# A change to a kernel

A Trainium2 kernel in Tile for eight cores. Each change is traced through the code before it is run; then its result is given, and at the end why.

## The inputs

From the reference program:

~~~python
kernel_name = 'mk_seq_preln_d1_jaxref_r8_61f6dc'
_drawn_inputs = setup_float32
def setup_float32(seed: int=0):
    np.random.seed(seed)
    _w = jnp.asarray
    def _L0_attn_setup():
        import jax, jax.numpy as jnp
        import numpy as np
        N_HEADS = 16
        HEAD_DIM = 64
        ROPE_THETA = 10000.0
        EPS = 1e-06
        def _rmsnorm(x, w):
            rms = jnp.sqrt(jnp.mean(jnp.square(x), axis=-1, keepdims=True) + EPS)
            return x / rms * w
        def _rope(x, cos, sin):
            x1, x2 = jnp.split(x, 2, axis=-1)
            return jnp.concatenate([x1 * cos - x2 * sin, x1 * sin + x2 * cos], axis=-1)
        key = jax.random.key(0)
        ks = jax.random.split(key, 3)
        B, T, C = (2, 256, 128)
        x = jax.random.normal(ks[0], (B, T, C), dtype=jnp.float32)
        wqkv = jax.random.normal(ks[1], (3 * N_HEADS * HEAD_DIM, C), dtype=jnp.float32) * C ** (-0.5)
        wo = jax.random.normal(ks[2], (C, N_HEADS * HEAD_DIM), dtype=jnp.float32) * (N_HEADS * HEAD_DIM) ** (-0.5)
        q_norm_w = jnp.ones((HEAD_DIM,), dtype=jnp.float32)
        k_norm_w = jnp.ones((HEAD_DIM,), dtype=jnp.float32)
        return {'x': x, 'wqkv': wqkv, 'wo': wo, 'q_norm_w': q_norm_w, 'k_norm_w': k_norm_w}
    _L0_attn_in = _L0_attn_setup()
    def _L0_ffn_setup():
        import math
        import jax, jax.numpy as jnp
        import numpy as np
        NUM_EXPERTS = 16
        TOP_K = 2
        CAPACITY_FACTOR = 1.25
        key = jax.random.key(0)
        k1, k2, k3, k4 = jax.random.split(key, 4)
        d, dff, E = (128, 512, NUM_EXPERTS)
        x = jax.random.normal(k1, (4, 256, d), dtype=jnp.float32)
        router_w = jax.random.normal(k2, (E, d), dtype=jnp.float32) * d ** (-0.5)
        router_b = jnp.zeros((E,), dtype=jnp.float32)
        w1 = jax.random.normal(k3, (E, d, dff), dtype=jnp.float32) * 0.02
        b1 = jnp.zeros((E, dff), dtype=jnp.float32)
        w2 = jax.random.normal(k4, (E, dff, d), dtype=jnp.float32) * 0.02
        b2 = jnp.zeros((E, d), dtype=jnp.float32)
        return {'x': x, 'router_w': router_w, 'router_b': router_b, 'w1': w1, 'b1': b1, 'w2': w2, 'b2': b2}
    _L0_ffn_in = _L0_ffn_setup()
    _d = {'L0_attn_x': _L0_attn_in['x'], 'L0_attn_wqkv': _L0_attn_in['wqkv'], 'L0_attn_wo': _L0_attn_in['wo'], 'L0_attn_q_norm_w': _L0_attn_in['q_norm_w'], 'L0_attn_k_norm_w': _L0_attn_in['k_norm_w'], 'L0_ffn_router_w': _L0_ffn_in['router_w'], 'L0_ffn_router_b': _L0_ffn_in['router_b'], 'L0_ffn_w1': _L0_ffn_in['w1'], 'L0_ffn_b1': _L0_ffn_in['b1'], 'L0_ffn_w2': _L0_ffn_in['w2'], 'L0_ffn_b2': _L0_ffn_in['b2']}
    _x0 = _d['L0_attn_x']
    _d['L0_attn_x'] = jax.random.normal(jax.random.fold_in(jax.random.key(0), 1), (8, 512, 128), dtype=_x0.dtype)
    del _x0
    return _d
def setup_float32(seed=0):
    import zlib
    import numpy as np
    out = dict(_drawn_inputs(seed))
    spreads = {'L0_attn_q_norm_w': (1.0, 0.2),
     'L0_attn_k_norm_w': (1.0, 0.2),
     'L0_ffn_router_b': (0.0, 0.294),
     'L0_ffn_b1': (0.0, 0.455),
     'L0_ffn_b2': (0.0, 0.1)}
    factors = {}
    for name, (base, spread) in spreads.items():
        noise = np.random.default_rng([zlib.crc32(name.encode()), seed]).standard_normal(out[name].shape)
        drawn = base * np.exp(spread * noise) if base else spread * noise
        out[name] = jnp.asarray(drawn.astype(out[name].dtype))
    for name, factor in factors.items():
        out[name] = (out[name] * factor).astype(out[name].dtype)
    return out
def setup_inputs():
    return {k: jnp.asarray(v).astype(jnp.bfloat16) for k, v in setup_float32(0).items()}
~~~

## The kernel

This version passes the check below. Parts that the changes do not touch are left out, as marked.

~~~python
import numpy as np
import ml_dtypes
import concourse.bass as bass
import concourse.tile as tile
from concourse import mybir
BF = mybir.dt.bfloat16
F32 = mybir.dt.float32
I32 = mybir.dt.int32
ALU = mybir.AluOpType
ACTF = mybir.ActivationFunctionType
AX = mybir.AxisListType
T, C, H, D, E, F = 512, 128, 16, 64, 16, 512
NT = T // 128
CAP = 640
LIMIT = 60.0
def input_shard_spec():
    return {"L0_attn_x": (("core_a", "core_b", "hbm"), None, None)}
def _consts():
    p = np.arange(128)
    ident = np.eye(128)
    blk = (p[:, None] // 32 == p[None, :] // 32) / 64.0
    tri = (p[None, :] >= p[:, None]).astype(np.float64)
    su = (p[:, None] < p[None, :]).astype(np.float64)
# ... lines 24 to 38 stand in the diff
    x, wqkv, wo = ins["L0_attn_x"], ins["L0_attn_wqkv"], ins["L0_attn_wo"]
    qw, kw = ins["L0_attn_q_norm_w"], ins["L0_attn_k_norm_w"]
    rw, rb = ins["L0_ffn_router_w"], ins["L0_ffn_router_b"]
    w1, b1, w2, b2 = ins["L0_ffn_w1"], ins["L0_ffn_b1"], ins["L0_ffn_w2"], ins["L0_ffn_b2"]
    out = outs[0]
    cb_d = nc.inline_tensor(_consts(), name="kconst_bf")
    rm_d = nc.inline_tensor(np.tril(np.ones((8, 8), np.float32), -1), name="kconst_rank")
    fc_d = nc.inline_tensor(_fconsts(), name="kconst_f32")
    from contextlib import ExitStack
    ET = mybir.EngineType
    with ExitStack() as st:
        cp = st.enter_context(tc.sbuf_pool(name="const", bufs=1))
        wks = ExitStack()
        wk = wks.enter_context(tc.sbuf_pool(name="work", bufs=2))
        st.enter_context(tc.manual_schedule(engines={ET.PE, ET.Activation, ET.DVE, ET.Pool}))
        ps = ExitStack()
        ps_s = ps.enter_context(tc.psum_pool(name="ps_s", bufs=2))
        ps_o = ps.enter_context(tc.psum_pool(name="ps_o", bufs=1))
        ps_m = ps.enter_context(tc.psum_pool(name="ps_m", bufs=2))
        V, S, P, X = nc.vector, nc.scalar, nc.gpsimd, nc.tensor
        zt = cp.tile([128, 512], BF, name="zt")
        V.memset(zt[:], 0.0)
        def warm(n):
            pw = ps_m.tile([128, 512], F32, name="m")
            for _ in range(n):
                X.matmul(pw[:], zt[:, 0:128], zt[:], start=True, stop=True)
        warm(8)
        xs = cp.tile([128, NT, C], BF, name="xs")
        nc.sync.dma_start(out=xs[:], in_=x.rearrange("b (p j) c -> p (b j) c", j=NT))
        wrow = cp.tile([4, 32], BF, name="wrow")
        S.dma_start(out=wrow[0:2, :], in_=qw.rearrange("(h i) -> h i", h=2))
        S.dma_start(out=wrow[2:4, :], in_=kw.rearrange("(h i) -> h i", h=2))
        S.preload_act_table_set("natural_log_exp_and_others")
        cb = cp.tile([128, 648], BF, name="cb")
        nc.sync.dma_start(out=cb[:], in_=cb_d[:, 0:648])
        wqk = cp.tile([128, 4, 2, 2, C], BF, name="wqk")
        def load_qk(g):
            for n in range(2):
                for h in range(2):
                    src = wqkv[1024 * n + 256 * g:1024 * n + 256 * g + 256, :].rearrange("(j h i) c -> h j i c", j=4, h=2)[h]
                    nc.sync.dma_start(out=wqk[:, g, n, h, :], in_=src)
        load_qk(0)
        cs = cp.tile([128, 1024], BF, name="cs")
        nc.sync.dma_start(out=cs[:], in_=cb_d[:, 648:648 + 1024])
        wvs = cp.tile([128, 8, C], BF, name="wvs")
        nc.sync.dma_start(out=wvs[:], in_=wqkv[2048:3072, :].rearrange("(n p) c -> p n c", p=128))
        for g in range(1, 4):
            load_qk(g)
        wosb = cp.tile([128, 8, 128], BF, name="wosb")
# ... lines 88 to 102 stand in the diff
        w2sb = cp.tile([128, E, 4, C], BF, name="w2sb")
        for q in range(4):
            nc.sync.dma_start(out=w1sb[:, 4 * q:4 * q + 4], in_=w1.rearrange("e d f -> d e f")[:, 4 * q:4 * q + 4])
            nc.sync.dma_start(out=w2sb[:, 4 * q:4 * q + 4], in_=w2.rearrange("e (k p) d -> p e k d", p=128)[:, 4 * q:4 * q + 4])
        ident, blk, tri, su, ones = (cb[:, 128 * i:128 * i + 128] for i in range(5))
        cos, sin = cs[:, 0:512], cs[:, 512:1024]
        pid = nc.gpsimd.partition_id()
        rmask = cp.tile([128, 8], F32, name="rmask")
        nc.gpsimd.dma_start(out=rmask[:], in_=rm_d[bass.ds(pid, 1), :].broadcast_to([128, 8]))
        va = cp.tile([128, NT, H, 65], BF, name="va")
        P.memset(va[:, :, :, 64:65], 1.0)
        st6 = wk.tile([128, NT, 6], F32, name="l1st")
        mv = wk.tile([128, NT, 2], F32, name="l1mv")
        rs = wk.tile([128, NT], F32, name="l1rs")
        for t in range(NT):
            V.bn_stats(out=st6[:, t, :], in_=xs[:, t, :])
        for t in range(NT):
            V.bn_aggr(out=mv[:, t, :], in_=st6[:, t, :])
        S.activation(out=rs[:], in_=mv[:, :, 1], func=ACTF.Ln, bias=1e-5)
        S.activation(out=rs[:], in_=rs[:], func=ACTF.Exp, scale=-0.5)
        wexp = cp.tile([4, 4, 32], BF, name="wexp")
        V.tensor_copy(wexp[:], wrow[:].unsqueeze(1).broadcast_to([4, 4, 32]))
        wf = cp.tile([128, 4], F32, name="wf")
        pr = ps_m.tile([128, 4], F32, name="m")
        X.matmul(pr[:], wexp[:].rearrange("k j i -> k (j i)"), ident[0:4, 0:4], start=True, stop=True)
        xn = cp.tile([128, NT, C], BF, name="xn")
        for t in range(NT):
            (V if t < 3 else P).tensor_scalar(out=xn[:, t, :], in0=xs[:, t, :], scalar1=mv[:, t, 0:1], scalar2=rs[:, t:t + 1], op0=ALU.subtract, op1=ALU.mult)
        S.copy(wf[:], pr[:])
        tab = cp.tile([128, 4, 2, 512], BF, name="tab")
        def table(eng, i):
            tr, hf = ((cos, 0), (sin, 1), (sin, 0), (cos, 1))[i]
            for n in range(2):
                eng.tensor_scalar(out=tab[:, i, n, :], in0=tr, scalar1=wf[:, 2 * n + hf:2 * n + hf + 1], scalar2=0.125 if n == 0 else 1.0, op0=ALU.mult, op1=ALU.mult)
        wqT = cp.tile([128, 4, 2, 2, 128], BF, name="wqT")
        def trans_qk(g, evac):
            pw = ps_m.tile([128, 512], BF, name="m")
            for n in range(4):
                X.transpose(pw[:, 128 * n:128 * n + 128], wqk[:, g, n // 2, n % 2, :], ident)
            evac(wqT[:, g].rearrange("c n h m -> c (n h m)"), pw[:])
        xT = cp.tile([128, T], BF, name="xT")
        pt = ps_m.tile([128, 512], BF, name="m")
        for t in range(NT):
            X.transpose(pt[:, 128 * t:128 * t + 128], xn[:, t, :], ident)
        V.tensor_copy(xT[:].rearrange("c (p j) -> c j p", j=NT), pt[:].rearrange("c (j p) -> c j p", j=NT))
        trans_qk(0, S.copy)
        table(P, 1)
# ... lines 150 to 153 left out
        def trans_v(b, evac):
            pw = ps_m.tile([128, 512], BF, name="m")
            for n in range(4):
                X.transpose(pw[:, 128 * n:128 * n + 128], wvs[:, 4 * b + n, :], ident)
            evac(wvT[:, 512 * b:512 * b + 512], pw[:])
        def v_proj(t, b, evac):
            pv = ps_m.tile([128, 512], F32, name="m")
            X.matmul(pv[:], xT[:, 128 * t:128 * t + 128], wvT[:, 512 * b:512 * b + 512], start=True, stop=True)
            evac(va[:, t, 8 * b:8 * b + 8, 0:64], pv[:].rearrange("p (h d) -> p h d", d=64))
        woT = cp.tile([128, 8, 128], BF, name="woT")
        rwT = cp.tile([128, 16], BF, name="rwT")
        b1T = cp.tile([128, 64], F32, name="b1T")
        def trans_wo(b, evac):
            pw = ps_m.tile([128, 512], BF, name="m")
            for n in range(4):
                X.transpose(pw[:, 128 * n:128 * n + 128], wosb[:, 4 * b + n, :], ident)
            evac(woT[:, 4 * b:4 * b + 4].rearrange("c n e -> c (n e)"), pw[:])
        def trans_small():
            pr = ps_m.tile([128, 16], BF, name="m")
            X.transpose(pr[:], rwsb[:], ident[0:16, 0:16])
            V.tensor_copy(rwT[:], pr[:])
            pr = ps_m.tile([128, 64], BF, name="m")
            X.transpose(pr[:], b1sb[:], ident[0:64, 0:64])
            V.tensor_copy(b1T[:], pr[:])
        oT = cp.tile([128, 8, T], BF, name="oT")
# ... lines 179 to 181 left out
        G = [dict() for _ in range(4)]
        def proj(g, hf, evq, evk):
            d = G[g]
            qkx = d["qk%d" % hf] = wk.tile([128, 2, 512], BF, name="qk%d" % hf)
            for n, ev in enumerate((evq, evk)):
                pq = ps_m.tile([128, 512], F32, name="m")
                X.matmul(pq[:], wqT[:, g, n, hf, :], xT[:], start=True, stop=True)
                ev(qkx[:, n, :], pq[:])
# ... lines 190 to 193 left out
        def rope(g):
# ... lines 195 to 197 left out
            P.tensor_mul(tb[:], B[:], tab[:, 1])
# ... lines 199 to 206 left out
        def ln(g, n):
# ... lines 208 to 210 left out
            S.activation(out=d["ln"][:, n, :], in_=d["p%d" % n][:], func=ACTF.Ln, bias=1e-6)
        def rstd(g):
            d = G[g]
            d["rr"] = wk.tile([128, 2, 512], BF, name="rr")
            S.activation(out=d["rr"][:], in_=d["ln"][:], func=ACTF.Exp, scale=-0.5)
# ... lines 216 to 219 left out
        def fin_b(g, eng):
            ta, tb, td, te = G[g]["t"]
            eng.tensor_sub(ta[:], ta[:], tb[:])
# ... lines 223 to 227 left out
        def scores(g, j):
# ... lines 229 to 232 left out
            w = T - 128 * j
            sp = [ps_s.tile([128, 2, 512], F32, name="s") for _ in range(2)]
            for hf, R in enumerate((RBa, RAa)):
                for h in range(4):
                    b = 32 * h
                    X.matmul(sp[h // 2][:, h % 2, 0:w], R[b:b + 32, g, 1, 128 * j:128 * j + 128], R[b:b + 32, g, 0, 128 * j:T], start=hf == 0, stop=hf == 1, tile_position=(b, 0))
            for hp in range(2):
                S.activation(out=pT[:, 2 * hp:2 * hp + 2, offs[j]:offs[j] + w], in_=sp[hp][:, :, 0:w], func=ACTF.Exp)
        def sel(g, j):
            v = G[g]["pT"][:, :, offs[j]:offs[j] + 128]
            P.affine_select(out=v, in_=v, pattern=[[0, 4], [1, 128]], compare_op=ALU.is_ge, fill=0.0, base=0, channel_multiplier=-1)
# ... lines 244 to 254 left out
        def norm(g, ip):
# ... lines 256 to 259 left out
            V.tensor_mul(d["ob"][:, 2 * ip:2 * ip + 2], pov[:, :, :, 0:64], rd[:].unsqueeze(3).broadcast_to([128, 2, 4, 64]))
        def pvt(g, ip, last=False):
            d = G[g]
            pt = ps_m.tile([128, 2, 256], BF, name="m")
            for i in range(2):
                for n in range(2):
                    X.transpose(pt[:, n, 128 * i:128 * i + 128], d["ob"][:, 2 * ip + i, 2 * n:2 * n + 2, :].rearrange("p h d -> p (h d)"), ident)
            V.tensor_copy(oT[:, 2 * g:2 * g + 2, 256 * ip:256 * ip + 256], pt[:])
        vc, sc = V.tensor_copy, S.copy
        def proj2(g, hf, pool, nm, evac):
# ... lines 270 to 274 left out
            evac(qkx[:], pq[:])
        def v_pair(t, b, evac):
# ... lines 277 to 279 left out
            evac(va[:, t:t + 2, 8 * b:8 * b + 8, 0:64], pv[:].rearrange("p t (h d) -> p t h d", d=64))
        d = G[0]
        proj2(0, 0, ps_s, "s", sc)
        proj2(0, 1, ps_s, "s", vc)
        trans_qk(1, sc)
        square(0, 0)
        d["sq1"] = wk.tile([128, 2, 512], BF, name="sq1")
        S.activation(out=d["sq1"][:], in_=d["qk1"][:], func=ACTF.Square)
        rope(0)
        warm(3)
        trans_v(0, sc)
# ... lines 291 to 298 left out
        proj2(1, 0, ps_o, "o", sc)
        proj(1, 1, sc, sc)
        square(1, 0)
        square(1, 1)
        trans_qk(2, sc)
        warm(6)
        def wo_part(lo, hi, px, stop=False):
            for t in range(NT):
                for n in range(lo, hi):
                    X.matmul(px[:, t, :], oT[:, n, t:T:NT], woT[:, n, :], start=n == 0 and t == 0, stop=stop and t == NT - 1 and n == hi - 1)
        am = cp.tile([4, 1], BF, name="am")
        V.tensor_reduce(out=am[:], in_=wrow[:], op=ALU.max, axis=AX.X, apply_absolute_value=True)
        pam = ps_m.tile([1, 4], F32, name="m")
        X.matmul(pam[:], am[:], ident[0:4, 0:4], start=True, stop=True)
# ... lines 313 to 315 left out
        V.reduce_max(out=bq[:], in_=amx[:].rearrange("o (n h) -> o n h", n=2), axis=AX.X)
# ... lines 317 to 319 left out
        V.tensor_scalar(out=flag[:], in0=bd2[:], scalar1=LIMIT / 8.0, scalar2=None, op0=ALU.is_gt)
        px = None
        for g in range(4):
            n, m, p = g + 1, g + 2, g - 1
            scores(g, 0)
            if n < 4:
# ... lines 326 to 330 left out
                fin_b(n, P)
# ... lines 332 to 338 left out
            else:
                v_pair(0, 0, sc)
            if g == 3:
                trans_small()
                unsafe = nc.values_load(flag[:], engines=(ET.PE, ET.Activation, ET.DVE, ET.Pool, ET.SP), min_val=0, max_val=1)
# ... lines 344 to 354 left out
            else:
                v_pair(2, 0, sc)
            if g == 1:
                trans_qk(3, vc)
            scores(g, 2)
            if m < 4:
                proj(m, 0, sc, vc)
# ... lines 362 to 366 left out
            if g == 1:
                trans_v(1, sc)
            if g == 2:
                v_proj(0, 1, sc)
                v_proj(1, 1, vc)
                trans_wo(0, sc)
            if g == 3:
# ... lines 374 to 377 left out
                px = ps_m.tile([128, NT, C], F32, name="m")
# ... lines 379 to 381 left out
            if m < 4:
                proj(m, 1, sc, vc)
                square(m, 1)
            if g == 2:
                v_proj(2, 1, sc)
                v_proj(3, 1, vc)
                trans_wo(1, sc)
# ... lines 389 to 397 left out
        x2 = cp.tile([128, NT, C], F32, name="x2")
        st6 = wk.tile([128, NT, 6], F32, name="l2st")
        mv = wk.tile([128, NT, 2], F32, name="l2mv")
        rs = wk.tile([128, NT], F32, name="l2rs")
# ... lines 402 to 404 left out
        with tc.If(unsafe > 0, preferred_fallthrough_block=False):
            fM = fk.tile([128, 896], F32, name="fM")
            P.memset(fM[:], 0.0)
            P.affine_select(out=fM[:], in_=fM[:], pattern=[[-1, 896]], compare_op=ALU.is_ge, fill=-1e30, base=384, channel_multiplier=1)
            with tc.For_i(0, 4, 1) as gi:
                Rg = fk.tile([128, 2, 2, 512], BF, name="fR")
                V.tensor_copy(Rg[:, 0], RAa[:, bass.ds(gi, 1)].rearrange("p g n t -> p (g n) t"))
                V.tensor_copy(Rg[:, 1], RBa[:, bass.ds(gi, 1)].rearrange("p g n t -> p (g n) t"))
                vg = fk.tile([128, NT, 4, 65], BF, name="fv")
                for j in range(NT):
                    V.tensor_copy(vg[:, j], va[:, j, bass.ds(gi * 4, 4), :])
                fob = fk.tile([128, 4, 4, 64], BF, name="ob")
                with tc.For_i(0, 4, 1) as qi:
                    Rq = fk.tile([128, 2, 128], BF, name="fq")
                    V.tensor_copy(Rq[:], Rg[:, :, 0, bass.ds(qi * 128, 128)])
                    for h in range(4):
# ... lines 421 to 425 left out
                        V.tensor_add(sb[:], sp[:, 0, :], fM[:, bass.ds(384 - qi * 128, 512)])
                        nm = fk.tile([128, 1], F32, name="fm")
                        V.reduce_max(out=nm[:], in_=sb[:], axis=AX.X)
                        V.tensor_scalar(out=nm[:], in0=nm[:], scalar1=-1.0, scalar2=None, op0=ALU.mult)
                        pb_ = fk.tile([128, 512], BF, name="fp")
                        S.activation(out=pb_[:], in_=sb[:], func=ACTF.Exp, bias=nm[:])
                        ptp = ps_o.tile([128, 512], BF, name="o")
                        for j in range(NT):
                            X.transpose(ptp[:, 128 * j:128 * j + 128], pb_[:, 128 * j:128 * j + 128], ident)
# ... lines 435 to 441 left out
                        V.tensor_scalar(out=fob[:, bass.ds(qi, 1), h].rearrange("p q d -> p (q d)"), in0=po[:, 0, 0:64], scalar1=rd[:], scalar2=None, op0=ALU.mult)
                for ip in range(2):
                    pt = ps_o.tile([128, 2, 256], BF, name="o")
                    for i in range(2):
                        for n in range(2):
                            X.transpose(pt[:, n, 128 * i:128 * i + 128], fob[:, 2 * ip + i, 2 * n:2 * n + 2, :].rearrange("p h d -> p (h d)"), ident)
                    V.tensor_copy(oT[:, bass.ds(gi * 2, 2), 256 * ip:256 * ip + 256], pt[:])
            wo_part(0, 8, px, True)
        fks.close()
        V.tensor_add(x2[:], px[:], xs[:])
        for t in range(NT):
            V.bn_stats(out=st6[:, t, :], in_=x2[:, t, :])
        for t in range(NT):
            V.bn_aggr(out=mv[:, t, :], in_=st6[:, t, :])
        S.activation(out=rs[:], in_=mv[:, :, 1], func=ACTF.Ln, bias=1e-5)
        S.activation(out=rs[:], in_=rs[:], func=ACTF.Exp, scale=-0.5)
        S.preload_act_table_set("gelu_and_others")
        warm(7)
        xc = cp.tile([128, NT, C], F32, name="xc")
        xh = cp.tile([128, NT, C], BF, name="xh")
        xl = cp.tile([128, NT, C], BF, name="xl")
        V.tensor_sub(xc[:], x2[:], mv[:, :, 0:1].broadcast_to([128, NT, C]))
# ... lines 464 to 476 stand in the diff
        hp = st.enter_context(tc.sbuf_pool(name="hp", bufs=2))
        ps_h = st.enter_context(tc.psum_pool(name="ps_h", bufs=3))
# ... lines 479 to 485 stand in the diff
            ph = ps_h.tile([128, 512], F32, name="h")
            X.matmul(ph[:], w1sb[:, e, 128 * k:128 * k + 128], x2T[:], start=True, stop=True)
            S.activation(out=HT[e][:, k, :], in_=ph[:], func=ACTF.Gelu, bias=b1T[:, 4 * e + k:4 * e + k + 1])
        def down(e, t):
            if t == 0:
# ... lines 491 to 608 stand in the diff
            V.reduce_sum(out=off[:], in_=cm[:].rearrange("p r e -> p e r"), axis=AX.X)
            gpos = mp.tile([128, NT, E], F32, name="gpos")
            V.tensor_add(gpos[:], pos[:], off[:].unsqueeze(1).broadcast_to([128, NT, E]))
            V.scalar_tensor_tensor(out=gt[:], in0=gpos[:], scalar=float(CAP), in1=pm[:], op0=ALU.is_lt, op1=ALU.mult)
            ks = mp.tile([128, NT], F32, name="ks")
            V.reduce_sum(out=ks[:], in_=gt[:], axis=AX.X)
            V.scalar_tensor_tensor(out=ks[:], in0=den[:], scalar=1e-9, in1=ks[:], op0=ALU.mult, op1=ALU.add)
            V.reciprocal(ks[:], ks[:])
            V.tensor_mul(gt[:], gt[:], ks[:].unsqueeze(2).broadcast_to([128, NT, E]))
            V.tensor_copy(gtb[:], gt[:])
        def bias2():
            gT = mp.tile([16, T], BF, name="gT")
            pg = ps_r.tile([16, T], BF, name="r")
            for t in range(NT):
                X.transpose(pg[:, 128 * t:128 * t + 128], gtb[:, t, :], ident)
            V.tensor_copy(gT[:], pg[:])
            for t in range(NT):
# ... lines 626 to 733 stand in the diff
                for k in range(4):
                    X.matmul(ph[:, k, :], w1sb[:, bass.ds(ev, 1), 128 * k:128 * k + 128].rearrange("p e f -> p (e f)"), xob[:], start=True, stop=True)
                Ho = mp.tile([128, 4, 128], BF, name="Ho")
                for k in range(4):
                    S.activation(out=Ho[:, k, :], in_=ph[:, k, :], func=ACTF.Gelu, bias=bc[:, k:k + 1])
                py = ps_y.tile([128, C], F32, name="y")
                for k in range(4):
                    X.matmul(py[:], Ho[:, k, :], w2sb[:, bass.ds(ev, 1), k, :].rearrange("p e c -> p (e c)"), start=k == 0, stop=k == 3)
                Yo = mp.tile([128, C], BF, name="Yo")
                V.tensor_scalar(out=Yo[:], in0=py[:], scalar1=xo[:, 128:129], scalar2=None, op0=ALU.mult)
                pa = ps_h.tile([128, NT, C], F32, name="h")
                for t in range(NT):
                    X.matmul(pa[:, t, :], GTo[:, 128 * t:128 * t + 128], Yo[:], start=True, stop=True)
                V.tensor_add(acc[:], acc[:], pa[:])
        V.tensor_add(ob_[:], acc[:], pcm[:])
        every = mp.tile([128, 8, NT * C], BF, name="every")
        with tc.collective(replica_groups=[list(range(8))], shared_outs=[every[:]], sems=1) as cc:
            (recv,) = cc.sems
            inc = cc.remote_dma_broadcast_einops(every[:], ob_[:].rearrange("p t c -> p (t c)"), remote_sem=recv, repeat="R p f -> S p R f")
            cc.wait_inc(recv, inc, acquire=[every[:]])
# ... lines 754 to 756 left out
~~~

## The check

Each version is built for the chip and then run in the instruction-level simulator with its race detector on. The run must end, and the outputs must be finite and agree with the reference within bounds. A version can fail by a data race, a semaphore race, a deadlock, NaN or inf, wrong values, a read of memory that it has not written, or a refusal by the build. The simulator fills memory that was never written with NaN and refuses most reads of bytes that still belong to an earlier tile. Tile gives a tile its slot at its first write; tiles of one tag take their slots in the order in which the code first writes them, while other ready work may be reordered; a deadlock over slots is found when the kernel is built.

## Change 1, to the kernel above

~~~diff
--- before.py
+++ after.py
@@ -24,15 +24,19 @@
     ones = np.ones((128, 128))
     ind = (p[:, None] // 32 == np.arange(4)[None, :]) / 64.0
     pad = np.zeros((128, 4))
-    io = np.broadcast_to(1.0 + p[None, :], (128, 128))
+    io = np.broadcast_to(np.repeat(np.where(p < BS, 1.0 + p, -5.0), 4)[None, :], (128, 512))
     inv = 1.0 / 10000.0 ** (np.arange(0, 64, 2, dtype=np.float32) / 64)
     fr = np.arange(T, dtype=np.float32)[None, :] * inv[p % 32][:, None]
     allc = np.concatenate([ident, blk, tri, su, ones, ind, pad, np.cos(fr), np.sin(fr), io], 1)
     return allc.astype(ml_dtypes.bfloat16)
-ND, NOV = 3, 7
+ND = 2
+BS = 128
+NI = 2
+NTH = 512 // BS - 1
+NOV = 1024 // (BS + 1)
 def _fconsts():
     p = np.arange(128)
-    thr = np.where(p[:, None] < ND, 1e9, np.array([[128.0, 256.0, 384.0]]))
+    thr = np.where(p[:, None] < ND, 1e9, BS * np.arange(1.0, NTH + 1)[None, :])
     return np.concatenate([thr, np.broadcast_to(np.arange(NOV)[None, :], (128, NOV)), p[:, None]], 1).astype(np.float32)
 def kernel(tc: tile.TileContext, ins: dict, outs: list) -> None:
     nc = tc.nc
@@ -88,15 +92,15 @@
         nc.sync.dma_start(out=wosb[:], in_=wo.rearrange("c (n e) -> c n e", e=128))
         b1sb = cp.tile([64, 128], BF, name="b1sb")
         nc.sync.dma_start(out=b1sb[:], in_=b1.rearrange("e (k f) -> (e k) f", f=128))
-        fc = cp.tile([128, 4 + NOV], F32, name="fc")
+        fc = cp.tile([128, NTH + NOV + 1], F32, name="fc")
         nc.sync.dma_start(out=fc[:], in_=fc_d[:, :])
-        io = cp.tile([128, 128], BF, name="io")
-        nc.sync.dma_start(out=io[:], in_=cb_d[:, 1672:1800])
-        thr3, i7, icol = fc[:, 0:3], fc[:, 3:3 + NOV], fc[:, 3 + NOV:4 + NOV]
+        io = cp.tile([128, 512], BF, name="io")
+        nc.sync.dma_start(out=io[:], in_=cb_d[:, 1672:2184])
+        thr, iov, icol = fc[:, 0:NTH], fc[:, NTH:NTH + NOV], fc[:, NTH + NOV:NTH + NOV + 1]
         rwsb = cp.tile([16, C], BF, name="rwsb")
         nc.sync.dma_start(out=rwsb[:], in_=rw[:, :])
-        rbs = cp.tile([1, E], BF, name="rbs")
-        nc.sync.dma_start(out=rbs[:], in_=rb.rearrange("(o e) -> o e", o=1))
+        rbs = cp.tile([128, E], BF, name="rbs")
+        nc.sync.dma_start(out=rbs[:], in_=rb.rearrange("(o e) -> o e", o=1).broadcast_to([128, E]))
         b2sb = cp.tile([16, 128], BF, name="b2sb")
         nc.sync.dma_start(out=b2sb[:], in_=b2[:, :])
         w1sb = cp.tile([128, E, F], BF, name="w1sb")
@@ -464,13 +468,13 @@
         rsb = rs[:].unsqueeze(2).broadcast_to([128, NT, C])
         for u in (0, 2):
             V.tensor_mul(xh[:, u:u + 2], xc[:, u:u + 2], rsb[:, u:u + 2])
-        P.tensor_mul(xc[:], xc[:], rsb)
+        for t in range(NT):
+            V.scalar_tensor_tensor(out=xl[:, t], in0=xc[:, t], scalar=rs[:, t:t + 1], in1=xh[:, t], op0=ALU.mult, op1=ALU.subtract)
         x2T = cp.tile([128, T], BF, name="x2T")
         pt = ps_m.tile([128, 512], BF, name="m")
         for t in range(NT):
             X.transpose(pt[:, 128 * t:128 * t + 128], xh[:, t, :], ident)
         S.copy(x2T[:], pt[:])
-        V.tensor_sub(xl[:], xc[:], xh[:])
         ps.close()
         wks.close()
         mp = st.enter_context(tc.sbuf_pool(name="moe", bufs=1))
@@ -479,7 +483,8 @@
         ps_y = st.enter_context(tc.psum_pool(name="ps_y", bufs=2))
         ps_r = st.enter_context(tc.psum_pool(name="ps_r", bufs=2))
         ps_c = st.enter_context(tc.psum_pool(name="ps_c", bufs=1))
-        HT, PY = {}, {}
+        vc, sc = V.tensor_copy, S.copy
+        HT, PY, YD = {}, {}, {}
         def up(e, k):
             if k == 0:
                 HT[e] = hp.tile([128, 4, T], BF, name="hT")
@@ -491,118 +496,133 @@
                 PY[e] = ps_y.tile([128, NT, C], F32, name="y")
             for k in range(4):
                 X.matmul(PY[e][:, t, :], HT[e][:, k, 128 * t:128 * t + 128], w2sb[:, e, k, :], start=k == 0, stop=k == 3)
+        def dense_out(e, evac):
+            YD[e] = mp.tile([128, NT, C], F32, name="yD%d" % e)
+            evac(YD[e][:], PY[e][:])
         acc = mp.tile([128, NT, C], F32, name="acc")
         gt = mp.tile([128, NT, E], F32, name="gt")
         def accum(e):
             for t in range(NT):
-                V.scalar_tensor_tensor(out=acc[:, t, :], in0=PY[e][:, t, :], scalar=gt[:, t, e:e + 1], in1=(acc if e else x2)[:, t, :], op0=ALU.mult, op1=ALU.add)
+                P.scalar_tensor_tensor(out=acc[:, t, :], in0=YD[e][:, t, :], scalar=gt[:, t, e:e + 1], in1=(acc if e else x2)[:, t, :], op0=ALU.mult, op1=ALU.add)
+        NM = E - ND
+        NBLK = NM + NI
+        SP = mp.tile([128, NBLK, 128, NT], BF, name="SP")
+        GT = mp.tile([128, NBLK, T], BF, name="GT")
+        xg = mp.tile([128, NBLK, 128], BF, name="xg")
+        gs = mp.tile([128, NBLK], F32, name="gs")
+        YB = mp.tile([128, NBLK, C], BF, name="YB")
+        slot = mp.tile([128, E, NT], BF, name="slot")
+        slo = mp.tile([128, NI, NT], BF, name="slo")
+        gco = mp.tile([128, NI, NT], BF, name="gco")
+        bco = mp.tile([128, NI, 4], F32, name="bco")
+        gtb = mp.tile([128, NT, E], BF, name="gtb")
+        HB, EV = {}, {}
+        iot = io[:].rearrange("p (s t) -> p s t", t=NT)
+        def sbuild(i, eng):
+            s_ = slot[:, ND + i, :] if i < NM else slo[:, i - NM, :]
+            eng.tensor_tensor(out=SP[:, i], in0=iot, in1=s_.unsqueeze(1).broadcast_to([128, 128, NT]), op=ALU.is_equal)
+        def gather(i, evac):
+            pg = ps_r.tile([128, 128], F32, name="r")
+            for t in range(NT):
+                X.matmul(pg[:], xh[:, t, :], SP[:, i, :, t], start=t == 0, stop=t == NT - 1)
+            evac(xg[:, i], pg[:])
+        def sup(i):
+            e = ND + i
+            ph = ps_h.tile([128, 4, 128], F32, name="h")
+            HB[i] = hp.tile([128, 4, 128], BF, name="hB")
+            for k in range(4):
+                w = w1sb[:, e, 128 * k:128 * k + 128] if i < NM else w1sb[:, bass.ds(EV[i - NM], 1), 128 * k:128 * k + 128].rearrange("p e f -> p (e f)")
+                X.matmul(ph[:, k, :], w, xg[:, i, :], start=True, stop=True)
+            for k in range(4):
+                b_ = b1T[:, 4 * e + k:4 * e + k + 1] if i < NM else bco[:, i - NM, k:k + 1]
+                S.activation(out=HB[i][:, k, :], in_=ph[:, k, :], func=ACTF.Gelu, bias=b_)
+        def sdown(i, evac):
+            py = ps_y.tile([128, C], F32, name="y")
+            for k in range(4):
+                w = w2sb[:, ND + i, k, :] if i < NM else w2sb[:, bass.ds(EV[i - NM], 1), k, :].rearrange("p e c -> p (e c)")
+                X.matmul(py[:], HB[i][:, k, :], w, start=k == 0, stop=k == 3)
+            evac(YB[:, i], py[:])
+        def slot_gates(lo, hi):
+            pg = ps_r.tile([128, NBLK], F32, name="r")
+            for i in range(lo, hi):
+                for t in range(NT):
+                    g_ = gtb[:, t, ND + i:ND + i + 1] if i < NM else gco[:, i - NM, t:t + 1]
+                    X.matmul(pg[:, i:i + 1], SP[:, i, :, t], g_, start=t == 0, stop=t == NT - 1)
+            V.tensor_copy(gs[:, lo:hi], pg[:, lo:hi])
+        def tr(i, act):
+            pt = ps_r.tile([128, T], BF, name="r")
+            for t in range(NT):
+                X.transpose(pt[:, 128 * t:128 * t + 128], SP[:, i, :, t], ident)
+            if act:
+                S.activation(out=GT[:, i], in_=pt[:], func=ACTF.Copy, scale=gs[:, i:i + 1])
+            else:
+                V.tensor_scalar(out=GT[:, i], in0=pt[:], scalar1=gs[:, i:i + 1], scalar2=None, op0=ALU.mult)
+        pcm = ps_c.tile([128, NT, C], F32, name="c")
+        def comb(i):
+            for t in range(NT):
+                X.matmul(pcm[:, t, :], GT[:, i, 128 * t:128 * t + 128], YB[:, i], start=False, stop=i == NBLK - 1 and t == NT - 1)
         for k in range(3):
             up(0, k)
+        pl = ps_r.tile([128, NT, E], F32, name="r")
+        for t in range(NT):
+            X.matmul(pl[:, t, :], x2T[:, 128 * t:128 * t + 128], rwT[:], start=t == 0, stop=False)
         xlT = mp.tile([128, T], BF, name="xlT")
         pt = ps_r.tile([128, 512], BF, name="r")
         for t in range(NT):
             X.transpose(pt[:, 128 * t:128 * t + 128], xl[:, t, :], ident)
         V.tensor_copy(xlT[:], pt[:])
         up(0, 3)
-        up(1, 0)
-        pl = ps_r.tile([128, NT, E], F32, name="r")
-        for t in range(NT):
-            X.matmul(pl[:, t, :], ones[0:1, :], rbs[:], start=True, stop=False)
-            X.matmul(pl[:, t, :], x2T[:, 128 * t:128 * t + 128], rwT[:], start=False, stop=False)
-            X.matmul(pl[:, t, :], xlT[:, 128 * t:128 * t + 128], rwT[:], start=False, stop=True)
+        for t in range(NT):
+            X.matmul(pl[:, t, :], xlT[:, 128 * t:128 * t + 128], rwT[:], start=False, stop=t == NT - 1)
         lg = mp.tile([128, NT, E], F32, name="lg")
-        V.tensor_copy(lg[:], pl[:])
+        V.tensor_add(lg[:], pl[:], rbs[:].unsqueeze(1).broadcast_to([128, NT, E]))
         m8 = mp.tile([128, NT, 8], F32, name="m8")
         for t in range(NT):
             V.max(out=m8[:, t, :], in_=lg[:, t, :])
         mask = mp.tile([128, NT, E], BF, name="mask")
         V.tensor_tensor(out=mask[:], in0=lg[:], in1=m8[:, :, 1:2].broadcast_to([128, NT, E]), op=ALU.is_ge)
-        pre = mp.tile([128, NT + 1, E], BF, name="pre")
+        tot = mp.tile([128, E], BF, name="tot")
+        with nc.allow_low_precision("counts up to 4"):
+            V.reduce_sum(out=tot[:], in_=mask[:].rearrange("p t e -> p e t"), axis=AX.X)
+        up(1, 0)
+        up(1, 1)
+        pc = ps_r.tile([128, 2, E], F32, name="r")
+        X.matmul(pc[:, 0, :], su, tot[:], start=True, stop=True)
+        X.matmul(pc[:, 1, :], ones, tot[:], start=True, stop=True)
+        pre = mp.tile([128, NT, E], BF, name="pre")
         P.memset(pre[:, 0, :], 0.0)
-        for t in range(NT):
-            V.tensor_add(pre[:, t + 1, :], pre[:, t, :], mask[:, t, :])
-        up(1, 1)
-        down(0, 0)
-        pc = ps_r.tile([128, 2, E], F32, name="r")
-        X.matmul(pc[:, 0, :], su, pre[:, NT, :], start=True, stop=True)
-        X.matmul(pc[:, 1, :], ones, pre[:, NT, :], start=True, stop=True)
+        P.tensor_copy(pre[:, 1, :], mask[:, 0, :])
+        V.tensor_add(pre[:, 2, :], mask[:, 0, :], mask[:, 1, :])
+        V.tensor_sub(pre[:, 3, :], tot[:], mask[:, 3, :])
         pos = mp.tile([128, NT, E], F32, name="pos")
-        V.tensor_tensor(out=pos[:], in0=pre[:, 0:NT], in1=pc[:, 0:1, :].broadcast_to([128, NT, E]), op=ALU.add)
-        slot = mp.tile([128, NT, E], BF, name="slot")
-        V.scalar_tensor_tensor(out=slot[:], in0=pos[:], scalar=1.0, in1=mask[:], op0=ALU.add, op1=ALU.mult)
-        SP = mp.tile([128, E, NT, 128], BF, name="SP")
-        def sbuild(e):
-            V.tensor_tensor(out=SP[:, e], in0=io[:].unsqueeze(1).broadcast_to([128, NT, 128]), in1=slot[:, :, e:e + 1].broadcast_to([128, NT, 128]), op=ALU.is_equal)
+        V.tensor_tensor(out=pos[:], in0=pre[:], in1=pc[:, 0:1, :].broadcast_to([128, NT, E]), op=ALU.add)
+        V.scalar_tensor_tensor(out=slot[:].rearrange("p e t -> p t e"), in0=pos[:], scalar=1.0, in1=mask[:], op0=ALU.add, op1=ALU.mult)
+        sbuild(0, V)
         cnt = mp.tile([128, E], F32, name="cnt")
         V.tensor_copy(cnt[:], pc[:, 1, :])
-        sbuild(ND)
-        sbuild(ND + 1)
-        up(1, 2)
-        down(0, 1)
-        up(1, 3)
-        down(0, 2)
         lsh = mp.tile([128, NT, E], F32, name="lsh")
         ms = mp.tile([128, NT], F32, name="ms")
         V.tensor_add(ms[:], m8[:, :, 0], m8[:, :, 1])
         V.scalar_tensor_tensor(out=lsh[:], in0=ms[:].unsqueeze(2).broadcast_to([128, NT, E]), scalar=-0.5, in1=lg[:], op0=ALU.mult, op1=ALU.add)
-        th = mp.tile([128, NT, E], F32, name="th")
         call = mp.tile([128, 8, E], F32, name="call")
         with tc.collective(replica_groups=[list(range(8))], shared_outs=[call[:]], sems=1) as cc:
             (recv,) = cc.sems
             inc = cc.remote_dma_broadcast_einops(call[:], cnt[:], remote_sem=recv, repeat="R p f -> S p R f")
             cc.wait_inc(recv, inc, acquire=[call[:]])
-        up(2, 0)
+        down(0, 0)
+        up(1, 2)
+        down(0, 1)
+        down(0, 2)
+        up(1, 3)
         down(0, 3)
+        th = mp.tile([128, NT, E], F32, name="th")
         S.activation(out=th[:], in_=lsh[:], func=ACTF.Tanh)
-        up(2, 1)
-        down(1, 0)
-        up(2, 2)
-        down(1, 1)
-        up(2, 3)
-        down(1, 2)
-        xg = mp.tile([128, E, 128], BF, name="xg")
-        GT = mp.tile([128, E, T], BF, name="GT")
-        gs = mp.tile([128, E], F32, name="gs")
-        gtb = mp.tile([128, NT, E], BF, name="gtb")
-        HB, YB = {}, {}
-        def gather(lo, hi, evac):
-            pg = ps_r.tile([128, 4, 128], F32, name="r")
-            for t in range(NT):
-                X.matmul(pg[:, 0:hi - lo, :], xh[:, t, :], SP[:, lo:hi, t, :], start=t == 0, stop=t == NT - 1)
-            evac(xg[:, lo:hi], pg[:, 0:hi - lo])
-        def tr(e, evac):
-            pt = ps_r.tile([128, T], BF, name="r")
-            for t in range(NT):
-                X.transpose(pt[:, 128 * t:128 * t + 128], SP[:, e, t, :], ident)
-            evac(GT[:, e], pt[:])
-        def slot_gates(lo, hi):
-            pg = ps_r.tile([128, E], F32, name="r")
-            for e in range(lo, hi):
-                for t in range(NT):
-                    X.matmul(pg[:, e:e + 1], SP[:, e, t, :], gtb[:, t, e:e + 1], start=t == 0, stop=t == NT - 1)
-            V.tensor_copy(gs[:, lo:hi], pg[:, lo:hi])
-        def sup(e):
-            ph = ps_h.tile([128, 4, 128], F32, name="h")
-            HB[e] = hp.tile([128, 4, 128], BF, name="hB")
-            for k in range(4):
-                X.matmul(ph[:, k, :], w1sb[:, e, 128 * k:128 * k + 128], xg[:, e, :], start=True, stop=True)
-            for k in range(4):
-                S.activation(out=HB[e][:, k, :], in_=ph[:, k, :], func=ACTF.Gelu, bias=b1T[:, 4 * e + k:4 * e + k + 1])
-        def sdown(e):
-            py = ps_y.tile([128, C], F32, name="y")
-            for k in range(4):
-                X.matmul(py[:], HB[e][:, k, :], w2sb[:, e, k, :], start=k == 0, stop=k == 3)
-            YB[e] = hp.tile([128, C], BF, name="yB")
-            V.tensor_scalar(out=YB[e][:], in0=py[:], scalar1=gs[:, e:e + 1], scalar2=None, op0=ALU.mult)
-        pcm = ps_c.tile([128, NT, C], F32, name="c")
-        def comb(e):
-            for t in range(NT):
-                X.matmul(pcm[:, t, :], GT[:, e, 128 * t:128 * t + 128], YB[e][:], start=False, stop=e == E - 1 and t == NT - 1)
-        def gates():
-            pm = mp.tile([128, NT, E], F32, name="pm")
-            den = mp.tile([128, NT], F32, name="den")
+        pm = mp.tile([128, NT, E], F32, name="pm")
+        den = mp.tile([128, NT], F32, name="den")
+        def gates_a():
             V.scalar_tensor_tensor(out=pm[:], in0=th[:], scalar=1.0, in1=mask[:], op0=ALU.add, op1=ALU.mult)
             V.reduce_sum(out=den[:], in_=pm[:], axis=AX.X)
+        def gates_b():
             cm = mp.tile([128, 8, E], F32, name="cm")
             V.tensor_mul(cm[:], call[:], rmask[:].unsqueeze(2).broadcast_to([128, 8, E]))
             off = mp.tile([128, E], F32, name="off")
@@ -626,108 +646,136 @@
                 X.matmul(pcm[:, t, :], gT[:, 128 * t:128 * t + 128], b2sb[:], start=t == 0, stop=False)
         eid = mp.tile([1, NOV + 1], I32, name="eid")
         base = mp.tile([128, NOV], F32, name="base")
-        def overflow_list():
+        nov = mp.tile([16, 1], BF, name="nov")
+        os_ = mp.tile([16, 2], F32, name="os_")
+        selT = mp.tile([16, NOV], BF, name="selT")
+        def further_a():
             po1 = ps_r.tile([16, 1], F32, name="r")
-            X.matmul(po1[:], pre[:, NT, :], ones[:, 0:1], start=True, stop=True)
-            cT = mp.tile([16, 1], F32, name="cT")
-            V.tensor_copy(cT[:], po1[:])
-            n3 = mp.tile([16, 3], F32, name="n3")
-            V.tensor_tensor(out=n3[:], in0=cT[:].broadcast_to([16, 3]), in1=thr3[0:16], op=ALU.is_gt)
-            nov = mp.tile([16, 1], BF, name="nov")
-            with nc.allow_low_precision("counts up to 3"):
+            X.matmul(po1[:], tot[:], ones[:, 0:1], start=True, stop=True)
+            n3 = mp.tile([16, NTH], F32, name="n3")
+            V.tensor_tensor(out=n3[:], in0=po1[:].broadcast_to([16, NTH]), in1=thr[0:16], op=ALU.is_gt)
+            with nc.allow_low_precision("small counts"):
                 V.reduce_sum(out=nov[:], in_=n3[:], axis=AX.X)
+        def further_b():
             po2 = ps_r.tile([16, 2], F32, name="r")
             X.matmul(po2[:, 0:1], su[0:16, 0:16], nov[:], start=True, stop=True)
             X.matmul(po2[:, 1:2], su[0:16, 0:16], nov[:], start=True, stop=False)
             X.matmul(po2[:, 1:2], ident[0:16, 0:16], nov[:], start=False, stop=True)
-            os_ = mp.tile([16, 2], F32, name="os_")
             V.tensor_copy(os_[:], po2[:])
             ge = mp.tile([16, NOV], F32, name="ge")
-            V.tensor_scalar(out=ge[:], in0=i7[0:16], scalar1=os_[:, 0:1], scalar2=None, op0=ALU.is_ge)
-            selT = mp.tile([16, NOV], BF, name="selT")
-            V.scalar_tensor_tensor(out=selT[:], in0=i7[0:16], scalar=os_[:, 1:2], in1=ge[:], op0=ALU.is_lt, op1=ALU.mult)
+            V.tensor_scalar(out=ge[:], in0=iov[0:16], scalar1=os_[:, 0:1], scalar2=None, op0=ALU.is_ge)
+            V.scalar_tensor_tensor(out=selT[:], in0=iov[0:16], scalar=os_[:, 1:2], in1=ge[:], op0=ALU.is_lt, op1=ALU.mult)
+        def further_c():
             ef = mp.tile([16, 2], BF, name="ef")
             V.tensor_copy(ef[:, 0:1], icol[0:16])
             V.tensor_scalar(out=ef[:, 1:2], in0=os_[:, 0:1], scalar1=-1.0, scalar2=1.0, op0=ALU.mult, op1=ALU.add)
             fb = mp.tile([16, 128], BF, name="fb")
             V.tensor_copy(fb[:], ef[:, 1:2].broadcast_to([16, 128]))
-            po3 = ps_r.tile([128, 2, 8], F32, name="r")
+            po3 = ps_r.tile([128, 2, NOV + 1], F32, name="r")
             X.matmul(po3[0:1, 0, 0:NOV], ef[:, 0:1], selT[:], start=True, stop=True)
             X.matmul(po3[0:1, 0, NOV:NOV + 1], ones[0:16, 0:1], nov[:], start=True, stop=True)
             X.matmul(po3[:, 1, 0:NOV], fb[:], selT[:], start=True, stop=True)
             V.tensor_copy(eid[:], po3[0:1, 0, :])
-            V.tensor_tensor(out=base[:], in0=po3[:, 1, 0:NOV], in1=i7, op=ALU.add)
-            V.tensor_scalar(out=base[:], in0=base[:], scalar1=128.0, scalar2=None, op0=ALU.mult)
-        vc, sc = V.tensor_copy, S.copy
-        gather(ND, ND + 2, vc)
-        for e in range(ND + 2, ND + 6):
-            sbuild(e)
-        sup(ND)
+            V.tensor_tensor(out=base[:], in0=po3[:, 1, 0:NOV], in1=iov, op=ALU.add)
+            V.tensor_scalar(out=base[:], in0=base[:], scalar1=float(BS), scalar2=None, op0=ALU.mult)
+        def pick(sl, gc, bc, bs, ev):
+            mk = hp.tile([128, NT], F32, name="mk")
+            V.scalar_tensor_tensor(out=mk[:], in0=pos[:, :, bass.ds(ev, 1)].rearrange("p t e -> p (t e)"), scalar=1.0, in1=mask[:, :, bass.ds(ev, 1)].rearrange("p t e -> p (t e)"), op0=ALU.add, op1=ALU.mult)
+            V.tensor_scalar(out=sl, in0=mk[:], scalar1=bs, scalar2=None, op0=ALU.subtract)
+            V.tensor_copy(gc, gt[:, :, bass.ds(ev, 1)].rearrange("p t e -> p (t e)"))
+            V.tensor_copy(bc, b1T[:, bass.ds(ev * 4, 4)])
+        def further_d():
+            for b in range(NI):
+                EV[b] = nc.values_load(eid[:, b:b + 1], engines=(ET.PE, ET.DVE), min_val=0, max_val=E - 1)
+                pick(slo[:, b], gco[:, b], bco[:, b], base[:, b:b + 1], EV[b])
+        DS, TC_ = {}, {}
+        sbuild(1, V)
+        gather(0, vc)
+        gates_a()
+        down(1, 0)
+        down(1, 1)
+        sup(0)
+        gather(1, vc)
+        down(1, 2)
         down(1, 3)
-        sup(ND + 1)
-        gather(ND + 2, ND + 6, sc)
-        gates()
-        tr(ND, sc)
+        dense_out(0, sc)
+        sbuild(2, V)
+        sbuild(3, V)
+        dense_out(1, vc)
+        sup(1)
+        gather(2, vc)
+        sdown(0, vc)
+        sbuild(4, V)
+        sbuild(5, V)
+        sup(2)
+        gather(3, vc)
+        sdown(1, vc)
+        gates_b()
         accum(0)
-        for t in range(NT):
-            down(2, t)
+        sup(3)
+        gather(4, vc)
+        sdown(2, vc)
         bias2()
-        slot_gates(ND, ND + 6)
-        accum(1)
-        accum(2)
-        for i, e in enumerate(range(ND, E)):
-            if e == ND + 2:
-                for u in range(ND + 6, ND + 10):
-                    sbuild(u)
-            if e == ND + 4:
-                gather(ND + 6, ND + 10, vc)
-                slot_gates(ND + 6, ND + 10)
-                for u in range(ND + 10, E):
-                    sbuild(u)
-            if e == ND + 6:
-                gather(ND + 10, E, vc)
-                slot_gates(ND + 10, E)
-                overflow_list()
-                nov_r = nc.values_load(eid[:, NOV:NOV + 1], engines=(ET.PE, ET.Activation, ET.DVE, ET.Pool, ET.SP), min_val=0, max_val=NOV)
-            if e + 1 < E:
-                tr(e + 1, sc if i % 2 else vc)
-            sdown(e)
-            if e + 2 < E:
-                sup(e + 2)
-            if e > ND:
-                comb(e - 1)
-        comb(E - 1)
+        slot_gates(0, 4)
+        further_a()
+        sbuild(6, V)
+        sbuild(7, V)
+        nt = 0
+        for i in range(4, NBLK + 1):
+            if i < NBLK:
+                sup(i)
+            if i == 4:
+                further_b()
+            if i == 5:
+                further_c()
+            if i == 6:
+                further_d()
+                accum(1)
+            if i + 4 < NBLK:
+                sbuild(i + 4, V)
+            if i + 1 < NBLK:
+                gather(i + 1, vc)
+            if i in (5, 8, 11):
+                slot_gates(i - 1, i + 2)
+            if i == 14:
+                slot_gates(i - 1, NBLK)
+            sdown(i - 1, vc)
+            for _ in range(2 if i % 3 == 0 else 1):
+                if nt < i - 1:
+                    tr(nt, nt % 2)
+                    if nt:
+                        comb(nt - 1)
+                    nt += 1
+        while nt < NBLK:
+            tr(nt, nt % 2)
+            comb(nt - 1)
+            nt += 1
+        nov_r = nc.values_load(eid[:, NOV:NOV + 1], engines=(ET.PE, ET.Activation, ET.DVE, ET.Pool, ET.SP), min_val=0, max_val=NOV)
+        comb(NBLK - 1)
         ob_ = mp.tile([128, NT, C], BF, name="ob_")
-        with tc.If(nov_r > 0, preferred_fallthrough_block=False):
-            with tc.For_i(0, nov_r, 1) as b:
+        with tc.If(nov_r > NI, preferred_fallthrough_block=False):
+            with tc.For_i(NI, nov_r, 1) as b:
                 ev = nc.values_load(eid[:, bass.ds(b, 1)], engines=(ET.PE, ET.DVE), min_val=0, max_val=E - 1)
-                sl = mp.tile([128, NT], F32, name="sl")
-                V.tensor_copy(sl[:], pos[:, :, bass.ds(ev, 1)].rearrange("p t e -> p (t e)"))
-                mk = mp.tile([128, NT], F32, name="mk")
-                V.tensor_copy(mk[:], mask[:, :, bass.ds(ev, 1)].rearrange("p t e -> p (t e)"))
-                V.scalar_tensor_tensor(out=sl[:], in0=sl[:], scalar=1.0, in1=mk[:], op0=ALU.add, op1=ALU.mult)
+                sl = mp.tile([128, NT], BF, name="sl")
+                gc = mp.tile([128, NT], BF, name="gc")
+                bc = mp.tile([128, 4], F32, name="bc")
                 bs = mp.tile([128, 1], F32, name="bs")
                 V.tensor_copy(bs[:], base[:, bass.ds(b, 1)])
-                V.tensor_scalar(out=sl[:], in0=sl[:], scalar1=bs[:], scalar2=None, op0=ALU.subtract)
-                gc = mp.tile([128, NT], BF, name="gc")
-                V.tensor_copy(gc[:], gt[:, :, bass.ds(ev, 1)].rearrange("p t e -> p (t e)"))
-                bc = mp.tile([128, 4], F32, name="bc")
-                V.tensor_copy(bc[:], b1T[:, bass.ds(ev * 4, 4)])
-                So = mp.tile([128, NT, 128], BF, name="So")
-                for t in range(NT):
-                    V.tensor_scalar(out=So[:, t, :], in0=io[:], scalar1=sl[:, t:t + 1], scalar2=None, op0=ALU.is_equal)
+                pick(sl[:], gc[:], bc[:], bs[:], ev)
+                So = mp.tile([128, 128, NT], BF, name="So")
+                V.tensor_tensor(out=So[:], in0=iot, in1=sl[:].unsqueeze(1).broadcast_to([128, 128, NT]), op=ALU.is_equal)
                 pg = ps_r.tile([128, 132], F32, name="r")
                 for t in range(NT):
-                    X.matmul(pg[:, 0:128], xh[:, t, :], So[:, t, :], start=t == 0, stop=t == NT - 1)
+                    X.matmul(pg[:, 0:128], xh[:, t, :], So[:, :, t], start=t == 0, stop=t == NT - 1)
                 for t in range(NT):
-                    X.matmul(pg[:, 128:129], So[:, t, :], gc[:, t:t + 1], start=t == 0, stop=t == NT - 1)
+                    X.matmul(pg[:, 128:129], So[:, :, t], gc[:, t:t + 1], start=t == 0, stop=t == NT - 1)
                 xo = mp.tile([128, 129], F32, name="xo")
                 V.tensor_copy(xo[:], pg[:, 0:129])
                 xob = mp.tile([128, 128], BF, name="xob")
                 V.tensor_copy(xob[:], xo[:, 0:128])
                 pt = ps_r.tile([128, T], BF, name="r")
                 for t in range(NT):
-                    X.transpose(pt[:, 128 * t:128 * t + 128], So[:, t, :], ident)
+                    X.transpose(pt[:, 128 * t:128 * t + 128], So[:, :, t], ident)
                 GTo = mp.tile([128, T], BF, name="GTo")
                 S.copy(GTo[:], pt[:])
                 ph = ps_h.tile([128, 4, 128], F32, name="h")
~~~

### Trace

1. Hunks in order.
   - `_consts`/`_fconsts`: `io` grows to 512 columns, `ND` goes 3→2, and `BS`, `NI`, `NTH` are new.
   - Loads: `io` and `rbs` change shape.
   - LayerNorm tail: `xl` now comes from a fused Vector op.
   - Dense part: `YD` copies PSUM out, and `accum` moves to Pool.
   - Sparse part: 14 expert blocks plus `NI`=2 further blocks held in `SP`, `GT`, `xg`, `gs`, `YB`.
   - Router: the bias is added on Vector, and `pre`/`tot` replace the running sum.
   - Overflow: split into `further_a`..`further_d`. The schedule loop is new, and the runtime loop starts at `NI`.

2. Constants. Columns are 5·128+4+4=648, then cos and sin to 1672, then 512 to 2184, which matches `cb_d[:, 1672:2184]`. `NTH`=512/128−1=3 and `NOV`=1024//129=7, so `fc` is 3+7+1=11 wide and `_fconsts` concatenates 3+7+1. `BS` is defined below `_consts` but is read only when that function is called. `io[4s+t]`=s+1, and the view "p (s t) -> p s t" gives s+1 for each t. Values up to 128 are exact in bf16.

3. `xl`. `xc*rs - xh` reads `rs` from the `wk` pool before `wks.close()`. `xc` stays unscaled, and no printed line reads it later. All operands are in SBUF. This closes.

4. Router logits. Can `start=t == 0` on only the first `pl` matmul lose data? That matmul clears the bits of the whole bank, and the next three overwrite their clear columns, as the Trainium skill says for groups on disjoint columns. The `xlT` matmuls then add. No other `start` touches this bank, because `pt` takes the second "r" slot. `lg` adds the SBUF `rbs` to one PSUM operand, so it is legal.

5. Positions. `pre` rows are 0, m0, m0+m1 and tot−m3, which equal the exclusive sums. `tot` is at most 4, and its reduction stands inside the low-precision allowance. `pc[:,0]` uses `su` and `pc[:,1]` uses `ones`. `slot` is written through a p-t-e view of [128,E,NT]. Values above 256 round in bf16 but never fall to 128 or below, so a false match in `sbuild` is impossible.

6. Slots of the dense part. "y" has two buffers, for `PY[0]` and `PY[1]`. `sdown(0)` needs one, and `dense_out(0, sc)` and `dense_out(1, vc)` are issued before it, so there is no cycle. "hT" holds two tiles. `YD` is SBUF, so Pool reads no PSUM. `accum(0)` follows `gates_b()`, which writes `gt`, and `accum(1)` comes at i=6. The Trainium skill does not say that Pool refuses `scalar_tensor_tensor`. Its operands are plain SBUF fp32.

7. "hB" has two buffers. Order: sup(0), sup(1), sdown(0), sup(2), sdown(1), sup(3), sdown(2), then at i=4 sup(4) and sdown(3). sup(i) reuses the slot of block i−2, whose sdown was issued one trip before. At i=16 only sdown(15) remains. "mk" is a separate small tag.

8. Build, gather and gate order. Before the loop `sbuild` covers 0..7 and `gather` covers 0..4. At i=4, `sbuild(8)` and `gather(5)`. At i=10, `sbuild(14)`. At i=11, `sbuild(15)`. `slo` and `gco` are written by `further_d` at i=6, so blocks 14 and 15 have their data. Gates cover (0,4), (4,7), (7,10), (10,13), (13,16). The last call at i=14 finds SP[13..15] built. Each column's group is complete before the next `start` clears the bank's bits.

9. The `tr`/`comb` loop, with `nt` after each trip: i=4→1, 5→2, 6→4, 7→5, 8→6, 9→8, 10→9, 11→10, 12→11 (the guard nt<11 stops the second), 13→12, 14→13, 15→14, 16→15. The while loop runs tr(15) and comb(14), then comb(15). Each `comb` runs once. `gs[nt]` is ready each time: tr(6) and tr(7) at i=9 use gates from i=5 and i=8, and tr(13) at i=15 uses those from i=14. `YB[nt-1]` has index below i−2, already written by `sdown`. `bias2()` issues the `pcm` start before any comb, and the stop is at comb(15).

10. Further-block arithmetic. For a real entry i of expert e, base=(1−start_e+i)·128, which is 128 for its first block. mk−128 then lies in 1..128 for the second 128 tokens. `eid` is 8 wide and `po3[0:1,0,:]` is 8 wide, all written. PE and DVE load `EV`. PE uses it in `sup`/`sdown`, and DVE uses it in `pick`. ACT uses the static `bco`. The thresholds read `po1` as the only PSUM input.

11. What happens when a core has fewer than two further blocks? The old loop ran only `nov_r` times, but the two inline blocks always run. An unused entry has a zero `selT` column, so `EV`=0 and base=i·128. Entry 0 with nov=0 has base 0, so `pick` gives `slo`=pos+1 for expert 0, which matches 1..128. `gco` holds expert 0's real gates. Expert 0 is already summed densely by `accum(0)`, so its first 128 tokens would be added twice. Nothing printed masks that.

12. When does it bite? Entry 1 unused (nov=1) has base 128, which matches only if expert 0 has more than 128 tokens on that core. So one overflow among experts 2..15 on every core nearly suffices. The mean load is 1024/16=64. With router bias spread 0.294, an expert needs a bias near two spreads above zero to reach 128, so whether every core has one turns on drawn values that the page does not show. Choosing two inline blocks suggests that overflow is usual for these inputs. The magnitude is also mild: an expert output near 0.1 on at most a quarter of a core's tokens for each unused block, beside outputs near 1.

13. Runtime loop. `tc.If(nov_r > NI)` and `For_i(NI, nov_r, 1)` continue at entry 2. `So` is [128,128,NT], and `So[:, :, t]` has step 4 within the partition, legal for TensorE. `sl` is bf16, and `bs` is copied before use. `nov_r` is loaded after `eid`.

14. `tr` applies `gs` as a per-partition scalar, on ACT as `Copy` with `scale`, or on Vector. GT rows are slots, so the gate lands on the right row. The single gate value was already bf16, so nothing is lost. Reading bf16 PSUM is allowed on both engines.

15. Space. `SP` and `GT` are 16 KiB each as before. `YB` adds 4 KiB, `YD` 4 KiB and `io` 0.75 KiB, while "yB" and the wider `slot` go. The growth is small. PSUM pools are unchanged at 3+2+2+1=8 banks.

16. Weighing. Order, slots, shapes and writers all close. The one open fault is step 11, which gives finite wrong values if a core has no overflow. It depends on the data. The riskiest new accesses otherwise are blocks 14 and 15, closed by `further_d()` at i=6 before `sbuild(14)` at i=10. The forecast is a pass, with wrong values as the main alternative.

Verdict before the run: it passes the check (chance of passing: 70 in 100).

### Result

The version was refused by the build.

~~~text
ValueError: I-1462: Engine Pool is invalid for TensorScalarPtr instruction. Must be DVE. A scalar_tensor_tensor runs only on the Vector engine (DVE), and the compiler refuses the program. Use nc.vector.scalar_tensor_tensor
~~~

## Trying a fix

The message refuses a `TensorScalarPtr` on Pool and names `scalar_tensor_tensor` as an operation for the Vector engine only. Change 1 rewrote `accum` from `V.scalar_tensor_tensor` to `P.scalar_tensor_tensor`. Copying `PY[e]` to the SBUF tile `YD[e]` in `dense_out` removed the PSUM operand, but the operation itself is still barred there, so step 6 closed too early. Every other printed `scalar_tensor_tensor` is on `V`. A repair has to supply acc = YD·gate + previous sum by operations that Pool takes. Returning the call to `V` would also build, but would undo the move to Pool. The kernel above already ran `P.tensor_mul` with a broadcast operand over [128, NT, C]. A multiply in place in `YD[e]`, then a `P.tensor_add`, therefore keeps the work on Pool without a new tile.

~~~diff
--- before.py
+++ after.py
@@ -503,6 +503,6 @@
         gt = mp.tile([128, NT, E], F32, name="gt")
         def accum(e):
-            for t in range(NT):
-                P.scalar_tensor_tensor(out=acc[:, t, :], in0=YD[e][:, t, :], scalar=gt[:, t, e:e + 1], in1=(acc if e else x2)[:, t, :], op0=ALU.mult, op1=ALU.add)
+            P.tensor_mul(YD[e][:], YD[e][:], gt[:, :, e:e + 1].broadcast_to([128, NT, C]))
+            P.tensor_add(acc[:], YD[e][:], (acc if e else x2)[:])
         NM = E - ND
         NBLK = NM + NI
~~~

Both Pool operations take fp32 SBUF operands of one shape, each `YD[e]` is read nowhere else, and Tile orders the in-place product before the sum. No tile or PSUM bank is added. The refusal should be gone. What it may have hidden is step 11: an unused inline block selects expert 0 again, which gives wrong values on a core whose further list is empty. Two inline blocks suggest that such cores are absent, so a pass is more likely. Chance of passing: 73 in 100.

The patched version gave wrong values.

~~~text
AssertionError: relative error 2.130968e-02 > 2e-2
assert 0.021309676849423913 < 0.02
~~~

### A second try, on top of the first

The Pool refusal is gone: the version builds and runs to its value check. Another fault now shows, an error of 0.0213 against 0.02, and step 11 already found its likely source. Both inline blocks always run. An unused entry b has a zero column in `selT`, so `eid` is 0 and `base` is 128·b. `pick` then numbers expert 0's tokens from `base`, with their real gates, although `accum(0)` adds all of them. With an empty list, entry 0 repeats tokens 1..128. The change set this off with `for b in range(NI):`. A repair can keep unused entries from matching `iot`. Subtracting 16 in `ef[:, 1:2]` and adding 16·BS to every `base` cancels only where a column selects an expert, and needs no further tile.

~~~diff
--- before.py
+++ after.py
@@ -669,5 +669,5 @@
             ef = mp.tile([16, 2], BF, name="ef")
             V.tensor_copy(ef[:, 0:1], icol[0:16])
-            V.tensor_scalar(out=ef[:, 1:2], in0=os_[:, 0:1], scalar1=-1.0, scalar2=1.0, op0=ALU.mult, op1=ALU.add)
+            V.tensor_scalar(out=ef[:, 1:2], in0=os_[:, 0:1], scalar1=-1.0, scalar2=-15.0, op0=ALU.mult, op1=ALU.add)
             fb = mp.tile([16, 128], BF, name="fb")
             V.tensor_copy(fb[:], ef[:, 1:2].broadcast_to([16, 128]))
@@ -678,5 +678,5 @@
             V.tensor_copy(eid[:], po3[0:1, 0, :])
             V.tensor_tensor(out=base[:], in0=po3[:, 1, 0:NOV], in1=iov, op=ALU.add)
-            V.tensor_scalar(out=base[:], in0=base[:], scalar1=float(BS), scalar2=None, op0=ALU.mult)
+            V.tensor_scalar(out=base[:], in0=base[:], scalar1=float(BS), scalar2=16.0 * BS, op0=ALU.mult, op1=ALU.add)
         def pick(sl, gc, bc, bs, ev):
             mk = hp.tile([128, NT], F32, name="mk")
~~~

A used entry keeps base=(1−start+i)·128, in small integers exact in bf16. An unused one gets at least 2048, so its slots stay at or below 512−2048 and never equal 1..128; `SP`, its gates and `GT` are then zero. The runtime loop reads used entries only. Order and space stay as they were. The remaining risk is that the narrow miss comes from rounding or from another wrong term, but the double count has a fitting size. Chance of passing: 82 in 100.

The patched version passed the check.

The first run confirms that the build accepts the Pool multiply and add. The second confirms that the three edits together pass; the `ef` and `base` edits form one pair and were not run apart, and nothing was run on a chip. The patch cures both faults for the check. It gives up the fused operation; unused blocks are still computed, and their `YB` rows need not be zero, since `sup` applies the bias in `bco`, but their zero `GT` makes `comb` add nothing. Clearing `gco` for them would also serve. No printed line supports "the double count has a fitting size".

## Why change 1 failed

The deciding rule is the build's own, and it stands in the message: the fused operation belongs to the Vector engine, whatever memory its operands lie in. Before the change `accum` ran on `V`, which protected these lines.

The second fault has its own rule: a block that always runs must add nothing when its list entry is unused. Before the change the runtime loop's bound `nov_r` kept unused entries from running at all.

On a chip. The build refuses this version, so no program exists and nothing reaches a chip.

The trace in hindsight. Step 6 went wrong. It visited the deciding line and closed it because "Its operands are plain SBUF fp32." Legal operands were taken to make a legal opcode. The printed code gave a warning: before the change `accum` was issued on `V` as well, while Pool's printed arithmetic uses `tensor_mul`, `tensor_scalar` or the subtract behind `fin_b(n, P)`. Such usage is evidence, not proof.

Step 11 was sound, and the runs bear it out: the value check failed once the build went through, and passed once unused entries could match no slot. Step 16 forecast a pass although step 12 left that fault open, and its "The one open fault is step 11" was false, because the Pool opcode in `accum` was a second one. Step 12 rested on a guessed magnitude "near 0.1" that no line supports, and on the idea that overflow is usual for these inputs. The first try's forecast leaned on the same idea, and its run gave wrong values.

The counts in steps 8 and 9 and the sizes in step 15 hold on a recount. Step 15 is wrong that a wider `slot` goes: `slot` holds 64 bf16 values per partition before and after the change, and it is `pre` that shrinks, from five rows to four.

To carry over. When a change moves an instruction from Vector to Pool, check that Pool accepts that opcode, apart from whether its operands lie in SBUF; and when blocks that ran only as often as a count said become unconditional, check that an unused one adds nothing.
